# A change to a kernel

A Trainium2 kernel in raw Bass. Each change is traced through the code before it is run; then its result is given, and at the end why.

## The inputs

The reference program's inputs, by name, type and shape:

~~~text
x: float32 [16, 128, 128]
cond_1024: float32 [16, 128]
L0_cond_Wx: float32 [128, 512]
L0_cond_Wh: float32 [128, 512]
L0_cond_b: float32 [512]
L0_attn_Wq: float32 [128, 16, 64]
L0_attn_Wkv_down: float32 [128, 32]
L0_attn_Wk_up: float32 [32, 16, 64]
L0_attn_Wv_up: float32 [32, 16, 64]
L0_attn_Wout: float32 [16, 64, 128]
L0_cond2_Wz: float32 [256, 128]
L0_cond2_bz: float32 [128]
L0_cond2_Wr: float32 [256, 128]
L0_cond2_br: float32 [128]
L0_cond2_Wh: float32 [256, 128]
L0_cond2_bh: float32 [128]
L0_cond2_Wp: float32 [128, 128]
L0_cond2_bp: float32 [128]
L0_ffn_gate_w: float32 [8, 128]
L0_ffn_w1: float32 [8, 128, 512]
L0_ffn_b1: float32 [8, 512]
L0_ffn_w2: float32 [8, 512, 128]
L0_ffn_b2: float32 [8, 128]
~~~

## The kernel

This version passes the check below. Parts that the changes do not touch are left out, as marked.

~~~python
import numpy as np
import concourse.bass as bass
from concourse import mybir
from contextlib import ExitStack
B, T, D = 16, 128, 128
H, HD, LD = 16, 64, 32
E, F = 8, 512
GS = 8
TOK = GS * B
NG = T // GS
TB = 8
NBLK = T // TB
HQ = 4
HG = H // HQ
NU = B // 4
FC = F // 128
NEG = -1.0e30
SH = 256.0
SW = 256.0
SP = SH * SW
W1_STEP = (17, 18, 19, 20, 21, 22, 23, 25)
LAG = 18
LAST = T + LAG
O_S, O_T, O_V, O_P = 2, 4, 5, 9
WARM_END = 30
FOLDS = (3, 4, 5, 6)
NHID = 8
STEPS = LAST + 8
TILES = [[0]] + [[2 * m - 1, 2 * m] for m in range(1, 7)] + [[13], [14], [15]]
NVIS = len(TILES)
UPS_ONE = (0, 0, 1, 1, 2, 2, 3, 3)
UPS_TWO = (30, 31, 32, 33, 38, 39, 40, 41)
FIRST_UP = {0: 30, 7: LAST - 8, 8: LAST - 4, 9: LAST}
DOWNS_TWO = ((34, "A", 0, 0), (34, "B", 0, 1), (35, "A", 1, 0), (35, "B", 1, 1), (36, "A", 2, 0), (36, "B", 2, 1),
             (37, "B", 3, 0), (38, "B", 3, 1), (42, "A", 4, 0), (42, "B", 4, 1), (43, "A", 5, 0), (43, "B", 5, 1),
             (44, "A", 6, 0), (44, "B", 6, 1), (45, "B", 7, 0), (46, "B", 7, 1))
DOWNS_FIRST = ((34, "A"), (34, "B"), (35, "A"), (35, "B"), (36, "A"), (36, "B"), (37, "B"), (38, "B"))
def unit_at(k, o):
    q, u = divmod(k - o, TB)
    return NU * (q - 1) + u if u < NU and 1 <= q <= NBLK else None
def period_at(k):
    q, r = divmod(k - O_P, TB)
    return q - 1 if r == 0 and 1 <= q <= NBLK else None
def latents_at(k):
    return k // GS - 1 if k % GS == 0 and GS <= k <= T else None
def visit_of(i):
    return [(m, tiles.index(i)) for m, tiles in enumerate(TILES) if i in tiles][0]
def route_stages(i):
    at = GS * i + (26 if i < NG - 1 else 25)
    return (at, at + 1, at + 2, at + 3, at + 3) if i > 12 else (at, at + 1, at + 6, at + 8, at + 8)
def down_bank(k, slot):
    return "Y" if slot == "B" else "C" if k % TB in (2, 3) and k < LAST else "V"
def up_tasks():
    tasks = {}
    for m, tiles in enumerate(TILES):
        for e in range(E):
            if len(tiles) == 1:
                tasks.setdefault((FIRST_UP[m] + UPS_ONE[e], e % 2), []).append((m, e, (0, 1, 2, 3)))
            else:
                for half in range(2):
                    tasks.setdefault((2 * TB * m + UPS_TWO[e], half), []).append((m, e, (2 * half, 2 * half + 1)))
    return tasks
# ... lines 63 to 75 left out
ROUTES, FIRST, SOFT, PICK, GATES = ({route_stages(i)[n]: i for i in range(NG)} for n in range(5))
UPS = up_tasks()
UP_NO, GELUS = {}, {}
# ... lines 79 to 82 left out
DOWN_AT = down_groups()
ORDER = {}
for _at in sorted(DOWN_AT):
    for _d in DOWN_AT[_at]:
        ORDER[_d] = len(ORDER)
def gelus_before(k, half=None):
    done = [GELUS[(m, e, h)] for (at, h), ups in UPS.items() if at < k and half in (None, h) for m, e, c in ups]
    return max(done, default=0)
def gelus_of(m, e):
    return max(n for (vm, ve, h), n in GELUS.items() if (vm, ve) == (m, e))
def downs_before(k, bank):
    return max([ORDER[d] + 1 for (at, slot), ds in DOWN_AT.items() if down_bank(at, slot) == bank and at < k for d in ds], default=0)
def count(at, upto):
    return len([k for k in range(upto) if at(k) is not None])
TO_GELU = [k for k, half in UPS if half == 0 and (k - 1, 0) not in UPS]
TO_EXP = [TB + O_S] + [k + 2 for k, half in UPS if half == 0 and (k + 1, 0) not in UPS and k < T]
def startup_fill(k):
    return 0 if k in FOLDS else 2
def slots_used(m, tg):
    return len([n for n in range(m) if n % 3 == m % 3 and tg < len(TILES[n])])
def build(nc, a, out):
# ... lines 104 to 106 left out
    ALU = mybir.AluOpType
    ACT = mybir.ActivationFunctionType
    AX = mybir.AxisListType
    ctx = ExitStack()
    with ctx:
        def sb(name, shape, dt=f32):
            return ctx.enter_context(nc.sbuf_tensor(name, shape, dt))
        def pb(name, shape, dt=f32):
            return ctx.enter_context(nc.psum_tensor(name, shape, dt))
        def sem(name):
            return ctx.enter_context(nc.semaphore(name))
# ... lines 118 to 126 left out
        b1 = sb("b1", [128, E, FC])
        b2 = sb("b2", [128, E * D])
        b2P = sb("b2P", [128, E * D], bf16)
# ... lines 130 to 149 left out
        tri = sb("tri", [128, E, E])
        w1 = sb("w1", [128, E, F])
        w1hi = sb("w1hi", [128, E, F], f16)
        w1lo = sb("w1lo", [128, E, F], f16)
        w2 = sb("w2", [128, E, FC, D])
# ... lines 155 to 181 left out
        P = sb("P", [128, 2, 4, 128])
# ... lines 183 to 186 left out
        OT = sb("OT", [128, 2, NU, 4, 32])
# ... lines 188 to 213 left out
        loaded_b = sem("loaded_b")
        loaded_i = sem("loaded_i")
        set_gbias = sem("set_gbias")
        loaded_w = sem("loaded_w")
        loaded_lx = sem("loaded_lx")
        loaded_h = sem("loaded_h")
        loaded_x0 = sem("loaded_x0")
        loaded_x = sem("loaded_x")
        loaded_fold = sem("loaded_fold")
        loaded_att = sem("loaded_att")
        loaded_gru = sem("loaded_gru")
        loaded_b2 = sem("loaded_b2")
        loaded_moe = sem("loaded_moe")
        cleared = sem("cleared")
        set_still = sem("set_still")
        set_bias = sem("set_bias")
        set_ind = sem("set_ind")
        set_hi = sem("set_hi")
        set_lo = sem("set_lo")
        set_lwx = sem("set_lwx")
        fold_qk = sem("fold_qk")
        fold_vo = sem("fold_vo")
        set_qk = sem("set_qk")
        set_qklo = sem("set_qklo")
        set_kvd = sem("set_kvd")
        set_vo = sem("set_vo")
        set_mask = sem("set_mask")
        set_gru = sem("set_gru")
        set_b2 = sem("set_b2")
        set_ones = sem("set_ones")
        set_b2lo = sem("set_b2lo")
# ... lines 245 to 298 left out
        block = ctx.enter_context(nc.Block())
        def whole(t):
            return t[tuple(slice(None) for _ in t.shape)]
        GATE = (slice(0, 3), slice(3, 4))
        HALVES = (0.5, 1.0)
        NCLEAR = 12
        PARTS = (0, 64, 96)
        def S_of(L, n):
            return (pS if n % 2 else pH[0])[:, :].rearrange("p (j t) -> p j t", j=4)[:, :, 0:L]
        V_ = pV[:, 0:256].rearrange("p (j c) -> p j c", j=4)
        def seq(t, p):
            return t[:, :].rearrange("p (t b) -> p t b", b=B)[:, TB * p:TB * (p + 1), :].rearrange("p t b -> p b t")
        def bank_of(k, slot):
            return {"Y": pY, "C": pC, "V": pV}[down_bank(k, slot)]
        def keys(p):
            return TB * (p + 1)
        @block.sync
        def _(sp):
            sp.dma_start(whole(lWh), a["lWh"]).then_inc(loaded_w, 16)
            sp.dma_start(whole(lWx), a["lWx"]).then_inc(loaded_lx, 16)
            sp.wait_ge(cleared, 2)
            for q in PARTS:
                sp.dma_start(bias[q:q + 4, :, :], a["bias"]).then_inc(loaded_b, 16)
                sp.dma_start(gscale[q:q + 4, :], a["gscale"]).then_inc(loaded_b, 16)
            for t, name in ((WqT, "WqT"), (WkT, "WkT"), (WvT, "WvT"), (Wout, "Wout")):
                sp.dma_start(t, a[name]).then_inc(loaded_fold, 16)
            sp.dma_start(whole(Wkvd), a["Wkvd"].unsqueeze(1).to_broadcast([128, HQ, LD])).then_inc(loaded_att, 16)
            for t, name in ((ident, "ident"), (mask32, "mask")):
                sp.dma_start(whole(t), a[name]).then_inc(loaded_att, 16)
            for t, name in ((gWh, "gWh"), (gWx, "gWx"), (gWp, "gWp"), (gateW, "gateW")):
                sp.dma_start(whole(t), a[name]).then_inc(loaded_gru, 16)
            sp.wait_ge(cleared, 5)
            for q in PARTS:
                sp.dma_start(b2[q:q + 1, :], a["b2"].rearrange("(o e) d -> o (e d)", o=1)).then_inc(loaded_b2, 16)
            for t, name in ((w1, "w1"), (tri, "tri"), (b1, "b1"), (w2, "w2")):
                sp.dma_start(whole(t), a[name]).then_inc(loaded_moe, 16)
            def spread_queries(n):
                p, u = divmod(n, NU)
                if u == 0:
                    sp.wait_ge(q_lo, p + 1)
                if n == 0:
                    sp.wait_ge(cleared, NCLEAR)
                if n >= 2:
                    sp.wait_ge(s_mm, n - 1)
                for q in range(HQ):
                    r = slice(32 * q, 32 * q + 32)
                    sp.dma_start(qbd[r, n % 2, :, :, q, :].rearrange("p j l c -> p (j l) c"),
                                 qh[r, p % 2, 4 * u:4 * u + 4, :, :, :].rearrange("p b l g t -> p (b l) (g t)")).then_inc(qbd_done[n % 2], 16)
            def store(i):
                m, tg = visit_of(i)
                sp.wait_ge(acc_done, ORDER[(m, E - 1, tg)] + 1)
                row = (2 + i) * TOK
                sp.dma_start(out[row:row + TOK, :], acc[:, m % 3, tg, :]).then_inc(stored[2 * (m % 3) + tg], 16)
            for k in range(STEPS + 2):
                n = unit_at(k, O_S)
# ... lines 354 to 361 left out
            for m in range(NVIS - 3, NVIS):
                for tg in range(2):
                    used = slots_used(m, tg) + (tg < len(TILES[m]))
                    if used:
                        sp.wait_ge(stored[2 * (m % 3) + tg], 16 * used)
        @block.gpsimd
        def _(pool):
            pool.memset(whole(bias), 0.0).then_inc(cleared, 1)
            pool.memset(whole(gscale), 0.0).then_inc(cleared, 1)
            pool.memset(whole(ind32), 0.0).then_inc(cleared, 1)
            pool.memset(whole(lT), 0.0).then_inc(cleared, 1)
            pool.memset(whole(b2), 0.0).then_inc(cleared, 1)
            pool.memset(whole(P), 0.0).then_inc(cleared, 1)
            pool.memset(whole(qbd), 0.0).then_inc(cleared, 1)
            pool.wait_ge(loaded_i, 3 * 16)
            pool.tensor_copy(whole(ind), whole(ind32)).then_inc(set_ind, 1)
            pool.wait_ge(set_bias, 6)
            pool.memset(whole(lathi), 0.0).then_inc(cleared, 1)
            pool.memset(whole(latlo), 0.0).then_inc(cleared, 1)
            pool.memset(latNhi[:, :, LD:LD + 1], 1.0).then_inc(cleared, 1)
            pool.memset(latNlo[:, :, LD:LD + 1], 0.0).then_inc(cleared, 1)
            pool.memset(g8[:, T + 1, :], SH / 2).then_inc(cleared, 1)
            assert NCLEAR == 12
            pool.memset(whole(onesP), 0.0).then_inc(set_ones, 1)
            pool.wait_ge(set_ones, 1)
            for q in PARTS:
                pool.memset(onesP[q:q + 1, :], 1.0).then_inc(set_ones, 1)
            pool.wait_ge(set_ones, 4)
            def split_latents(G):
                c = slice(GS * G, GS * G + GS)
                pool.wait_ge(lat_done, G + 1)
                pool.tensor_copy(lathi[:, :, c], latT[:, :, c]).then_inc(lat_split, 1)
                pool.wait_ge(lat_split, 2 * G + 1)
                pool.tensor_tensor(latlo[:, :, c], latT[:, :, c], lathi[:, :, c], ALU.subtract).then_inc(lat_split, 1)
                pool.wait_ge(lat_split, 2 * G + 2)
            def rank_experts(n):
                e, g = eq[:, n % 2, :, :], gt[:, n % 2, :, :]
                pool.wait_ge(r_cmp, 2 * n + 1)
                pool.tensor_tensor(e, e, tri[:, :, :], ALU.mult).then_inc(r_rank, 1)
                pool.wait_ge(r_cmp, 2 * n + 2)
                pool.wait_ge(r_rank, 2 * n + 1)
                pool.tensor_tensor(g, g, e, ALU.add).then_inc(r_rank, 1)
                pool.wait_ge(r_rank, 2 * n + 2)
# ... lines 405 to 410 left out
        def _(pe):
            def mm(o, lhsT, rhs, start=False, stop=True):
                return nc.tensor.matmul(o, lhsT=lhsT, rhs=rhs, start=start, stop=stop, skip_group_check=True)
            def flat(t):
                return t.rearrange("p a b -> p (a b)")
            def keep_warm(k, n):
                if k == 8:
                    pe.wait_ge(set_vo, 1)
                for _ in range(n):
                    mm((pY if k < 8 else pH[1])[:, :], still[:, 0:128], still[:, :], start=True)
            def l_fill(G):
                if G:
                    pe.wait_ge(l_tanh, GS * G)
                mm(pL[:, :, :, :].rearrange("p g s b -> p (g s b)"), biasP[:, 0, :], ind[:, :], start=True)
                if G == 0:
                    pe.wait_ge(set_lwx, 2)
                    pe.wait_ge(loaded_x0, 16)
                if G == 1:
                    pe.wait_ge(loaded_x, 16)
                for g in range(4):
                    mm(pL[:, g, :, :].rearrange("p s b -> p (s b)"), lWx[:, g, :], xT[:, G * TOK:(G + 1) * TOK])
            def l_step(t):
                s = t % GS
                if t:
                    pe.wait_ge(l_hi, t)
                for g in range(4):
                    mm(pL[:, g, s, :], lWhi[:, g, :], hhi[:, t, :])
                    mm(pL[:, g, s, :], lWlo[:, g, :], hhi[:, t, :])
                if t:
                    pe.wait_ge(l_lo, t)
                for g in range(4):
                    last = mm(pL[:, g, s, :], lWhi[:, g, :], hlo[:, t, :])
                last.then_inc(l_gates, 1)
            def lat_q(G, k):
                hi, lo = (flat(t[:, GS * G + 1:GS * G + GS + 1, :]) for t in (hhi, hlo))
                pe.wait_ge(l_lo, GS * G + GS)
                if G == 0:
                    pe.wait_ge(set_kvd, 2)
# ... lines 449 to 455 left out
                M = pY[:, 3 * TOK:4 * TOK]
# ... lines 457 to 467 left out
            def scores(n, k):
                p, u = divmod(n, NU)
                L, S4 = keys(p), S_of(keys(p), n)
                if n == 0:
                    pe.wait_ge(set_mask, 2)
                pe.wait_ge(lat_split, 2 * (p + 1))
                pe.wait_ge(qbd_done[n % 2], 16 * HQ * (n // 2 + 1))
                if n >= 2:
                    pe.wait_ge(exp_done, 4 * (n - 1))
                if n % 2:
                    if count(period_at, k):
                        pe.wait_ge(x1_done, count(period_at, k))
                elif gelus_before(k, 0):
                    pe.wait_ge(gelu, gelus_before(k, 0))
                mm(S4[:, :, L - TB:L], ident16[:, :], cmask[:, :, :], start=True)
                for j in range(4):
                    b = 4 * u + j
                    S = S4[:, j, :]
                    mm(S, flat(qbd[:, n % 2, j, 0, :, :]), lathi[:, b, 0:L])
                    mm(S, flat(qbd[:, n % 2, j, 0, :, :]), latlo[:, b, 0:L])
                    last = mm(S, flat(qbd[:, n % 2, j, 1, :, :]), lathi[:, b, 0:L])
                last.then_inc(s_mm, 1)
            def turn_probs(n, k):
                pe.wait_ge(exp_done, 4 * (n + 1))
                pe.wait_ge(q_lo, n // NU + 1)
                if n:
                    pe.wait_ge(pt_split, n)
                if downs_before(k, "C"):
                    pe.wait_ge(acc_done, downs_before(k, "C"))
                for j in range(4):
                    last = nc.tensor.transpose(pC[:, 128 * j:128 * (j + 1)], P[:, n % 2, j, :], ident[:, :])
                last.then_inc(pt_mm, 1)
            def copied(k):
                routed = len([j for j in ROUTES if j < k])
                if routed:
                    pe.wait_ge(r_copy, 2 * routed)
            def values(n, k):
                p, u = divmod(n, NU)
                pe.wait_ge(pt_split, n + 1)
                pe.wait_ge(latn_done, 2 * (p + 1))
                if n:
                    pe.wait_ge(on_done, n)
                if downs_before(k, "V"):
                    pe.wait_ge(acc_done, downs_before(k, "V"))
                copied(k)
                for j in range(4):
                    b = 4 * u + j
                    mm(V_[:, j, 0:LD + 1], PThi[:, n % 2, j, :], latNhi[:, b, :], start=(j == 0))
                    mm(V_[:, j, 0:LD + 1], PThi[:, n % 2, j, :], latNlo[:, b, :])
                    last = mm(V_[:, j, 0:LD + 1], PTlo[:, n % 2, j, :], latNhi[:, b, :])
                last.then_inc(o_mm, 1)
            def project(p):
                pe.wait_ge(ot_done, NU * (p + 1))
                if p == 0:
                    pe.wait_ge(set_vo, 1)
                else:
                    pe.wait_ge(x1_done, p)
                pe.wait_ge(exp_done, 4 * NU * (p + 1))
                for g in range(HG):
                    o = OT[:, p % 2, :, :, TB * g:TB * (g + 1)].rearrange("p u j t -> p (u j) t")
                    last = mm(pS[:, 0:TOK], Wvo[:, g, :], o, start=(g == 0))
                last.then_inc(proj_mm, 1)
            def g_fill(G):
                if G == 0:
                    pe.wait_ge(set_gru, 8)
                    pe.wait_ge(set_gbias, 6)
                else:
                    pe.wait_ge(g_c, GS * G)
                pe.wait_ge(x1_done, G + 1)
                mm(pG[:, :, :, :].rearrange("p g s b -> p (g s b)"), biasP[:, 1, :], ind[:, :], start=True)
                for g in range(3):
                    mm(pG[:, g, :, :].rearrange("p s b -> p (s b)"), gWx[:, g, :], x1T[:, G * TOK:(G + 1) * TOK])
# ... lines 540 to 554 left out
            def g_candidate(t):
                pe.wait_ge(g_rh, t + 1)
                W = gW1 if t % 4 == 0 else gW2
                mm(pG[:, 2, t % GS, :], W[:, 2, :], gRZ[:, 0, :]).then_inc(g_cand, 1)
            def g_propagate(t):
                pe.wait_ge(g_h, t + 1)
                mm(pG[:, 3, (t + 1) % GS, :], gWp[:, :], g8[:, t, :]).then_inc(g_prop, 1)
            def route_x(n, k):
                pe.wait_ge(g_h, GS * (n + 1))
                copied(k)
                pe.wait_ge(on_done, count(lambda j: unit_at(j, O_V), k + 1))
                if downs_before(k + 1, "V"):
                    pe.wait_ge(acc_done, downs_before(k + 1, "V"))
                mm(pV[:, 256:256 + E], flat(g8[:, GS * n:GS * (n + 1), :]), gateW[:, :], start=True)
                nc.tensor.transpose(pV[:, 384:512], x1T[:, n * TOK:(n + 1) * TOK], ident[:, :]).then_inc(r_mm, 1)
            def expert_up(m, e, half, chunks, k):
# ... lines 571 to 573 left out
                W = len(tiles) * TOK
                pe.wait_ge(g_lo, GS * (tiles[-1] + 1))
                if gelus_before(k, half):
                    pe.wait_ge(gelu, gelus_before(k, half))
                if half == 0 and count(lambda j: unit_at(j, O_S), k):
                    pe.wait_ge(exp_done, 4 * count(lambda j: unit_at(j, O_S), k - 1))
# ... lines 580 to 586 left out
            def experts_down(k, slot):
                for at, (m, e, tg) in enumerate(DOWN_AT[(k, slot)]):
                    n = ORDER[(m, e, tg)]
                    pe.wait_ge(gelu, gelus_of(m, e))
                    if n == 0:
                        pe.wait_ge(set_b2, 6)
                        pe.wait_ge(set_ones, 4)
                    if at == 0:
# ... lines 595 to 604 left out
                    Y = bank_of(k, slot)[:, D * at:D * (at + 1)]
# ... lines 606 to 609 left out
            pe.wait_ge(set_still, 1)
            keep_warm(0, 20)
            pe.wait_ge(set_bias, 6)
            pe.wait_ge(set_ind, 1)
            l_fill(0)
            pe.wait_ge(set_hi, 3)
            pe.wait_ge(set_lo, 2)
            for k in range(STEPS):
                t, g = k, k - LAG
                prop = 0 <= g < T - 1 and g % 4 == 3
                if 0 <= g < T:
                    g_step(g)
                if t < LAG:
                    l_step(t)
                    keep_warm(k, startup_fill(k))
                if unit_at(k, O_T) is not None:
                    turn_probs(unit_at(k, O_T), k)
                if unit_at(k, O_V) is not None:
                    values(unit_at(k, O_V), k)
                elif LAG <= k < WARM_END:
                    keep_warm(k, 4)
                if period_at(k) is not None:
                    project(period_at(k))
                if latents_at(k) is not None:
                    lat_q(latents_at(k), k)
                if (k, "A") in DOWN_AT:
                    experts_down(k, "A")
                if 0 <= g < T:
                    g_candidate(g)
                if LAG <= t < T:
                    l_step(t)
                for m, e, chunks in UPS.get((k, 0), []):
                    expert_up(m, e, 0, chunks, k)
                if (g + 1) % GS == 0 and 0 <= g + 1 < T:
# ... lines 644 to 649 left out
                if prop:
                    g_propagate(g)
                if t % GS == GS - 1 and t + 1 < T:
                    l_fill((t + 1) // GS)
                for m, e, chunks in UPS.get((k, 1), []):
                    expert_up(m, e, 1, chunks, k)
                if k in ROUTES:
                    route_x(ROUTES[k], k)
                if k in (3, 4):
                    pe.wait_ge(loaded_fold, 4 * 16)
                    for h in range(8 * (k - 3), 8 * (k - 2)):
                        last = mm(pH[0][:, LD * h:LD * (h + 1)], WqT[:, h, :], WkT[:, h, :], start=(h % 8 == 0))
                    last.then_inc(fold_qk, 1)
                if k in (5, 6):
                    for h in range(8 * (k - 5), 8 * (k - 4)):
                        q, hg = h % HQ, h // HQ
                        last = mm(pH[1][32 * q:32 * q + 32, D * hg:D * (hg + 1)], WvT[:, h, :], Wout[:, h, :], start=True)
                    last.then_inc(fold_vo, 1)
                if k < WARM_END:
                    keep_warm(k, startup_fill(k))
                if unit_at(k, O_S) is not None:
                    scores(unit_at(k, O_S), k)
                if k < LAG:
                    keep_warm(k, startup_fill(k))
        @block.scalar
        def _(act):
            A = nc.scalar.activation
            act.dma_start(whole(h0T), a["h0T"]).then_inc(loaded_h, 16)
            act.dma_start(xT[:, 0:TOK], a["xT"][:, 0:TOK]).then_inc(loaded_x0, 16)
            act.wait_ge(cleared, 3)
            for q in PARTS:
                act.dma_start(ind32[q:q + 4, :], a["ind"][0:4, :]).then_inc(loaded_i, 16)
            act.wait_ge(loaded_w, 16)
            for g, half in zip(GATE, HALVES):
                A(lWhi[:, g, :], lWh[:, g, :], ACT.Copy, scale=half * SW).then_inc(set_hi, 1)
            act.wait_ge(loaded_h, 16)
            A(hhi[:, 0, :], h0T[:, :], ACT.Copy, scale=SH).then_inc(set_hi, 1)
            act.wait_ge(loaded_lx, 16)
            for g, half in zip(GATE, HALVES):
                A(lWx[:, g, :], lWx[:, g, :], ACT.Copy, scale=half * SP).then_inc(set_lwx, 1)
            act.dma_start(xT[:, TOK:], a["xT"][:, TOK:]).then_inc(loaded_x, 16)
            act.wait_ge(cleared, 4)
            act.wait_ge(set_still, 1)
            def setup(k):
                if k == 4:
                    act.wait_ge(loaded_att, 3 * 16)
                    A(Wkvdhi[:, :], Wkvd[:, :, :].rearrange("p q c -> p (q c)"), ACT.Copy, scale=SW).then_inc(set_kvd, 1)
                    A(ident16[:, :], ident[:, :], ACT.Copy).then_inc(set_mask, 1)
                if k == 6:
                    act.wait_ge(fold_qk, 2)
                    A(Wqkhi[:, :], pH[0][:, :], ACT.Copy, scale=SW / HD ** 0.5).then_inc(set_qk, 1)
                if k == 7:
                    act.wait_ge(fold_vo, 2)
                    A(Wvo[:, :, :].rearrange("p g d -> p (g d)"), pH[1][:, :], ACT.Copy).then_inc(set_vo, 1)
                if k == 9:
                    act.wait_ge(loaded_gru, 4 * 16)
                    A(gW1[:, :, :], gWh[:, :, :], ACT.Copy, scale=0.5 * SP).then_inc(set_gru, 1)
                if k == 10:
                    A(gW2[:, :, :], gWh[:, :, :], ACT.Copy, scale=0.5 * SW).then_inc(set_gru, 1)
                if k == 13:
                    A(gWx[:, 0:2, :], gWx[:, 0:2, :], ACT.Copy, scale=0.5 * SP).then_inc(set_gru, 1)
                    A(gWx[:, 2, :], gWx[:, 2, :], ACT.Copy, scale=SP).then_inc(set_gru, 1)
                if k == 15:
                    A(gWp[:, :], gWp[:, :], ACT.Copy, scale=SW).then_inc(set_gru, 1)
                    A(gateW[:, :], gateW[:, :], ACT.Copy, scale=1.0 / SH).then_inc(set_gru, 1)
                    act.wait_ge(set_gru, 2)
                    A(gWhi[:, :, :], gW2[:, 0:2, :], ACT.Copy).then_inc(set_gru, 1)
                if k in (26, 27):
                    c = slice(512 * (k - 26), 512 * (k - 25))
                    act.wait_ge(loaded_b2, 3 * 16)
                    A(b2P[:, c], b2[:, c], ACT.Copy).then_inc(set_b2, 1)
                if k in (28, 29):
                    c = slice(512 * (k - 28), 512 * (k - 27))
                    act.wait_ge(set_b2lo, k - 27)
                    A(b2P[64:128, c], b2[64:128, c], ACT.Copy).then_inc(set_b2, 1)
                if k in (30, 31):
                    c = slice(512 * (k - 30), 512 * (k - 29))
                    act.wait_ge(set_b2lo, k - 27)
                    A(b2P[96:128, c], b2[96:128, c], ACT.Copy).then_inc(set_b2, 1)
                if k in W1_STEP:
                    e = W1_STEP.index(k)
                    act.wait_ge(loaded_moe, 4 * 16)
                    A(w1hi[:, e, :], w1[:, e, :], ACT.Copy, scale=SW).then_inc(set_w1hi, 1)
                if k == 12:
                    act.wait_ge(loaded_h, 16)
                    A(gp, h0T[:, :], ACT.Copy).then_inc(g_p, 1)
            def q_copy(p):
                act.wait_ge(q_mm, p + 1)
                if p >= 2:
                    for half in range(2):
                        act.wait_ge(qbd_done[half], 16 * HQ * NU // 2 * (p - 1))
                A(qh[:, p % 2, :, 0, :, :], pC[:, :].rearrange("p (g s b) -> p b g s", g=HG, b=B),
                  ACT.Copy, scale=1.0 / SP).then_inc(q_hi, 1)
            def exps(n):
                L = keys(n // NU)
                act.wait_ge(mx_done, n + 1)
                if n == 0:
                    act.wait_ge(cleared, NCLEAR)
                if n >= 2:
                    act.wait_ge(pt_mm, n - 1)
                for j in range(4):
                    A(P[:, n % 2, j, 0:L], S_of(L, n)[:, j, :], ACT.Exp, bias=mx[:, n % 2, j:j + 1]).then_inc(exp_done, 1)
            def pt_copy(n):
                act.wait_ge(pt_mm, n + 1)
                if n >= 2:
                    act.wait_ge(o_mm, n - 1)
                A(PThi[:, n % 2, :, :].rearrange("p j q -> p (j q)"), pC[:, :], ACT.Copy, scale=SH).then_inc(pt_done, 1)
            def activate(m, e, half, chunks):
                n = UP_NO[(m, e, half)]
                act.wait_ge(up_mm, n + 1)
                if n == 0:
                    act.wait_ge(loaded_moe, 4 * 16)
                if m:
                    act.wait_ge(down_mm, max(ORDER[(m - 1, e, tg)] for tg in range(len(TILES[m - 1]))) + 1)
                W = TOK * len(TILES[m])
                for at, c in enumerate(chunks):
                    A(hid[:, e % NHID, c, 0:W], pH[half][:, W * at:W * (at + 1)], ACT.Gelu,
                      bias=b1[:, e, c:c + 1], scale=1.0 / SP).then_inc(gelu, 1)
            for k in range(STEPS):
                t, g = k, k - LAG
                if 0 <= g < T:
                    act.wait_ge(g_rz, g + 1)
                    A(gT[:, :, :], pG[:, 0:2, g % GS, :], ACT.Tanh, scale=1.0 / SP).then_inc(g_tanh, 1)
                if k >= LAG:
                    setup(k)
                if k in TO_EXP:
                    A(spare[:, 1:2], still[:, 0:1], ACT.Exp)
                for m, e, chunks in UPS.get((k - 1, 0), []):
                    activate(m, e, 0, chunks)
                if k % TB == 0:
# ... lines 780 to 784 left out
                if 0 <= g < T:
                    act.wait_ge(g_cand, g + 1)
                    A(gC[:, :], pG[:, 2, g % GS, :], ACT.Tanh, scale=1.0 / SP).then_inc(g_c, 1)
                if t < T:
                    act.wait_ge(l_gates, t + 1)
                    A(lT[:, 0:4, :], pL[:, :, t % GS, :], ACT.Tanh, scale=1.0 / SP).then_inc(l_tanh, 1)
                if unit_at(k, O_T) is not None and not early and k >= LAG:
                    pt_copy(unit_at(k, O_T))
# ... lines 793 to 797 left out
                if 0 <= g < T - 1 and g % 4 == 3:
                    act.wait_ge(g_prop, g // 4 + 1)
                    A(gp, pG[:, 3, (g + 1) % GS, :], ACT.Tanh, scale=1.0 / SP).then_inc(g_p, 1)
                if t < T:
                    act.wait_ge(l_c, t + 1)
# ... lines 803 to 818 left out
        def _(dve):
            V = nc.vector
            V.memset(whole(still), 0.0).then_inc(set_still, 1)
            V.memset(latNhi[:, :, 0:LD], 0.0)
            V.memset(latNlo[:, :, 0:LD], 0.0)
            def split_bias(n, at):
# ... lines 825 to 832 left out
                else:
                    q = (64, 96)[at // 2 - 1]
                    dve.wait_ge(done, at)
                    V.tensor_tensor(P32[q:128, :], P32[q:128, :], Pq[q:128, :], ALU.subtract).then_inc(done, 1)
            dve.wait_ge(set_hi, 3)
            for g, half in zip(GATE, HALVES):
                last = V.scalar_tensor_tensor(lWlo[:, g, :], lWh[:, g, :], half * SW, lWhi[:, g, :], ALU.mult, ALU.subtract)
            last.then_inc(set_lo, 1)
            V.scalar_tensor_tensor(hlo[:, 0, :], h0T[:, :], SH, hhi[:, 0, :], ALU.mult, ALU.subtract).then_inc(set_lo, 1)
            dve.wait_ge(loaded_b, 6 * 16)
            for at in range(6):
                split_bias(0, at)
            def setup(k):
                if k < 6:
                    split_bias(1, k)
                if k == 7:
                    dve.wait_ge(set_kvd, 1)
                    V.scalar_tensor_tensor(Wkvdlo[:, :], Wkvd[:, :, :].rearrange("p q c -> p (q c)"), SW, Wkvdhi[:, :],
                                           ALU.mult, ALU.subtract).then_inc(set_kvd, 1)
                    dve.wait_ge(set_qk, 1)
                    V.scalar_tensor_tensor(Wqklo[:, :], pH[0][:, :], SW / HD ** 0.5, Wqkhi[:, :],
                                           ALU.mult, ALU.subtract).then_inc(set_qklo, 1)
                if k == 16:
                    dve.wait_ge(set_gru, 7)
                    V.tensor_tensor(gWlo[:, :, :], gW2[:, 0:2, :], gWhi[:, :, :], ALU.subtract).then_inc(set_gru, 1)
                if k == 8:
                    V.tensor_copy(cmask[:, :, :], mask32[:, :].unsqueeze(1).to_broadcast([128, 4, TB])).then_inc(set_mask, 1)
            def lat_copy(G):
                dve.wait_ge(lat_mm, G + 1)
                if G == 0:
                    dve.wait_ge(cleared, NCLEAR)
                V.tensor_scalar(latT[:, :, GS * G:GS * G + GS], pY[:, 3 * TOK:4 * TOK].rearrange("p (s b) -> p b s", b=B),
                                1.0 / SP, None, ALU.mult).then_inc(lat_done, 1)
            def q_rest(p):
                dve.wait_ge(q_hi, p + 1)
                V.scalar_tensor_tensor(qh[:, p % 2, :, 1, :, :],
                                       pC[:, :].rearrange("p (g s b) -> p b g s", g=HG, b=B), 1.0 / SP,
                                       qh[:, p % 2, :, 0, :, :], ALU.mult, ALU.subtract).then_inc(q_lo, 1)
            def turn_latents(p, whole_t, turned):
                j = p // 4
                rows = slice(32 * j, 32 * j + 32)
                dve.wait_ge(lat_split, 2 * (p + 1))
                if p:
                    dve.wait_ge(o_mm, NU * p)
                V.transpose(turned[rows, :, 0:LD], whole_t[rows, :, 32 * j:32 * j + 32]).then_inc(latn_done, 1)
            def maximum(n):
                dve.wait_ge(s_mm, n + 1)
                if n >= 2:
                    dve.wait_ge(exp_done, 4 * (n - 1))
                V.tensor_reduce(mx[:, n % 2, :], S_of(keys(n // NU), n), AX.X, ALU.max, negate=True).then_inc(mx_done, 1)
            def pt_rest(n):
                dve.wait_ge(pt_done, n + 1)
                if n >= 2:
                    dve.wait_ge(o_mm, n - 1)
                V.scalar_tensor_tensor(PTlo[:, n % 2, :, :].rearrange("p j q -> p (j q)"), pC[:, :], SH,
                                       PThi[:, n % 2, :, :].rearrange("p j q -> p (j q)"), ALU.mult, ALU.subtract).then_inc(pt_split, 1)
            def invert(n):
                dve.wait_ge(o_mm, n + 1)
                V.reciprocal(rs[:, :].unsqueeze(2), V_[:, :, LD:LD + 1]).then_inc(rs_done, 1)
            def normalise(n):
                dve.wait_ge(rs_done, n + 1)
                V.tensor_tensor(On[:, :, :], V_[:, :, 0:LD], rs[:, :].unsqueeze(2).to_broadcast([128, 4, LD]),
                                ALU.mult).then_inc(on_done, 1)
            def turn_values(n):
                p, u = divmod(n, NU)
                dve.wait_ge(on_done, n + 1)
                if p >= 2:
                    dve.wait_ge(proj_mm, p - 1)
                V.transpose(OT[:, p % 2, u, :, :], On[:, :, :]).then_inc(ot_done, 1)
            def add_x(p):
                dve.wait_ge(proj_mm, p + 1)
                if p == 0:
                    dve.wait_ge(loaded_x, 16)
                    dve.wait_ge(loaded_x0, 16)
                V.tensor_tensor(seq(x1T, p), pS[:, 0:TOK].rearrange("p (b t) -> p b t", b=B), seq(xT, p),
                                ALU.add).then_inc(x1_done, 1)
            def route_copy(n):
                m, tg = visit_of(n)
                h = n % 2
                dve.wait_ge(r_mm, n + 1)
                V.tensor_scalar(lg[:, h, :], pV[:, 256:256 + E], 0.5, None, ALU.mult).then_inc(r_copy, 1)
                if slots_used(m, tg):
                    dve.wait_ge(stored[2 * (m % 3) + tg], 16 * slots_used(m, tg))
                V.tensor_copy(acc[:, m % 3, tg, :], pV[:, 384:512]).then_inc(r_copy, 1)
            def route_first(n):
                h, at = n % 2, 10 * (n // 2)
                dve.wait_ge(r_copy, 2 * n + 1)
                V.tensor_reduce(lmax[:, h, :], lg[:, h, :], AX.X, ALU.max, negate=True).then_inc(route[h], 1)
                li, lj = lg[:, h, :].unsqueeze(2).to_broadcast([128, E, E]), lg[:, h, :].unsqueeze(1).to_broadcast([128, E, E])
                V.tensor_tensor(eq[:, h, :, :], lj, li, ALU.is_equal).then_inc(r_cmp, 1)
                V.tensor_tensor(gt[:, h, :, :], lj, li, ALU.is_gt).then_inc(r_cmp, 1)
            def route_soft(n):
                h, at = n % 2, 10 * (n // 2)
                dve.wait_ge(r_th, n + 1)
                V.tensor_scalar(den[:, h, :], th[:, h, :], -1.0, 1.0, ALU.mult, ALU.add).then_inc(route[h], 1)
                dve.wait_ge(route[h], at + 2)
                V.reciprocal(den[:, h, :], den[:, h, :]).then_inc(route[h], 1)
                dve.wait_ge(route[h], at + 3)
                V.scalar_tensor_tensor(ex[:, h, :], th[:, h, :], 1.0, den[:, h, :], ALU.add, ALU.mult).then_inc(route[h], 1)
            def route_pick(n):
                h, at = n % 2, 10 * (n // 2)
                dve.wait_ge(route[h], at + 4)
                V.tensor_reduce(sums[:, h, 0:1], ex[:, h, :], AX.X, ALU.add).then_inc(route[h], 1)
                dve.wait_ge(r_rank, 2 * n + 2)
                V.tensor_reduce(rank[:, h, :], gt[:, h, :, :], AX.X, ALU.add).then_inc(r_ranked, 1)
                dve.wait_ge(r_ranked, n + 1)
                V.scalar_tensor_tensor(picked[:, h, :], rank[:, h, :], 2.0, ex[:, h, :], ALU.is_lt, ALU.mult).then_inc(route[h], 1)
                dve.wait_ge(route[h], at + 6)
                V.tensor_reduce(sums[:, h, 1:2], picked[:, h, :], AX.X, ALU.add).then_inc(route[h], 1)
            def route_gates(n):
                m, tg = visit_of(n)
                h, at = n % 2, 10 * (n // 2)
                dve.wait_ge(route[h], at + 7)
                V.scalar_tensor_tensor(sums[:, h, 2:3], sums[:, h, 0:1], 1.0e-9, sums[:, h, 1:2], ALU.mult, ALU.add).then_inc(route[h], 1)
                dve.wait_ge(route[h], at + 8)
                V.reciprocal(sums[:, h, 3:4], sums[:, h, 2:3]).then_inc(route[h], 1)
                dve.wait_ge(route[h], at + 9)
                V.tensor_scalar(gates[:, m % 3, tg, :], picked[:, h, :], sums[:, h, 3:4], None, ALU.mult).then_inc(route[h], 1)
            def combine(k, slot):
                dve.wait_ge(down_mm, ORDER[DOWN_AT[(k, slot)][-1]] + 1)
                for at, (m, e, tg) in enumerate(DOWN_AT[(k, slot)]):
                    if e == 0:
                        i = TILES[m][tg]
                        dve.wait_ge(route[i % 2], 10 * (i // 2 + 1))
                        dve.wait_ge(r_copy, 2 * (i + 1))
                    else:
                        dve.wait_ge(acc_done, ORDER[(m, e - 1, tg)] + 1)
                    V.scalar_tensor_tensor(acc[:, m % 3, tg, :], bank_of(k, slot)[:, D * at:D * (at + 1)], gates[:, m % 3, tg, e:e + 1],
                                           acc[:, m % 3, tg, :], ALU.mult, ALU.add).then_inc(acc_done, 1)
            def between(k):
                if unit_at(k, O_T) is not None:
                    pt_rest(unit_at(k, O_T))
                if unit_at(k, O_V) is not None:
                    normalise(unit_at(k, O_V))
                    turn_values(unit_at(k, O_V))
                if k in GATES:
                    route_gates(GATES[k])
                if (k, "A") in DOWN_AT:
                    combine(k, "A")
                if k in FIRST:
                    route_first(FIRST[k])
                if k in SOFT and SOFT[k] > 12:
                    route_soft(SOFT[k])
                if k % TB == 1 and TB < k <= T + 1:
                    turn_latents(k // TB - 1, lathi, latNhi)
                if k % TB == 2 and TB < k <= T + 2:
                    turn_latents(k // TB - 1, latlo, latNlo)
            def setup_late(k):
                if k in (27, 28):
                    c = slice(512 * (k - 27), 512 * (k - 26))
                    dve.wait_ge(set_b2, k - 26)
                    V.tensor_tensor(b2[64:128, c], b2[64:128, c], b2P[64:128, c], ALU.subtract).then_inc(set_b2lo, 1)
                if k in (29, 30):
                    c = slice(512 * (k - 29), 512 * (k - 28))
                    dve.wait_ge(set_b2, k - 26)
                    V.tensor_tensor(b2[96:128, c], b2[96:128, c], b2P[96:128, c], ALU.subtract).then_inc(set_b2lo, 1)
                if k - 1 in W1_STEP:
                    e = W1_STEP.index(k - 1)
                    dve.wait_ge(set_w1hi, e + 1)
                    V.scalar_tensor_tensor(w1lo[:, e, :], w1[:, e, :], SW, w1hi[:, e, :], ALU.mult, ALU.subtract).then_inc(set_w1, 1)
            def after_latents(k):
                setup_late(k)
                if latents_at(k) is not None:
                    lat_copy(latents_at(k))
                if latents_at(k - 1) is not None:
                    q_rest(latents_at(k - 1))
                if period_at(k) is not None:
                    add_x(period_at(k))
            for k in range(STEPS):
                t, g = k, k - LAG
                if 0 <= g < T:
                    at = T if g % 4 == 0 else g - 1
                    prev, last = g8[:, at, :], T + 1
                    dve.wait_ge(g_tanh, g + 1)
# ... lines 1007 to 1019 left out
                if 0 <= g < T:
# ... lines 1021 to 1026 left out
                    dve.wait_ge(g_h, g + 1)
                    V.tensor_tensor(glo[:, g, :], g8[:, g, :], ghi[:, g, :], ALU.subtract).then_inc(g_lo, 1)
                if t < T:
                    dve.wait_ge(l_tanh, t + 1)
# ... lines 1031 to 1034 left out
                if t < T:
                    dve.wait_ge(l_mul, t + 1)
                    V.scalar_tensor_tensor(lT[:, 4, :], lP[:, 1, :], 0.5, lP[:, 0, :], ALU.mult, ALU.add).then_inc(l_c, 1)
                if k >= LAG:
                    between(k)
                if t < T:
                    dve.wait_ge(l_tc, t + 1)
                    V.tensor_tensor(hhi[:, t + 1, :], oK[:, :], lC[:, :], ALU.mult).then_inc(l_hi, 1)
                    V.tensor_tensor(hfull[:, :], oK[:, :], lC[:, :], ALU.mult).then_inc(l_h, 1)
                    dve.wait_ge(l_h, t + 1)
                    V.tensor_tensor(hlo[:, t + 1, :], hfull[:, :], hhi[:, t + 1, :], ALU.subtract).then_inc(l_lo, 1)
                if k < LAG:
                    after_latents(k)
                    between(k)
                setup(k)
                if k in ROUTES:
                    route_copy(ROUTES[k])
            combine(STEPS - 1, "B")
def kernel(**inputs):
    import concourse.bacc as _bacc
    from concourse.bass_utils import run_bass_kernel_spmd as _run
    x = {k: np.asarray(v) for k, v in inputs.items()}
    wq = x["L0_attn_Wq"]
    gz, gr, gh = x["L0_cond2_Wz"], x["L0_cond2_Wr"], x["L0_cond2_Wh"]
    q = np.arange(128) % TB
    cols = np.arange(4 * TOK) // TOK
    arrays = {
# ... lines 1062 to 1089 left out
    for name, v in arrays.items():
        v = np.ascontiguousarray(v)
        given[f"in_{name}"] = v
        aps[name] = nc.dram_tensor(f"in_{name}", v.shape, mybir.dt.from_np(v.dtype), kind="ExternalInput").ap()
    out = nc.dram_tensor("out", ((NG + 2) * TOK, D), mybir.dt.float32, kind="ExternalOutput").ap()
# ... lines 1095 to 1099 left out
~~~

## The check

Each version is built for the chip and then run in the instruction-level simulator with its race detector on. The run must end, and the outputs must be finite and agree with the reference within bounds. A version can fail by a data race, a semaphore race, a deadlock, NaN or inf, wrong values, a read of memory that it has not written, or a refusal by the build. The simulator fills memory that was never written with NaN and refuses most reads of bytes that still belong to an earlier tile. The race detector takes semaphore waits and drains, with what follows from them, as order. Queue order serves between TensorE's matmuls and transposes, except in the row-tile case below; on another engine it does not order a compute instruction's write after an earlier compute instruction's read, whatever the distance. It also counts as data races, when nothing orders them, two engines on one PSUM bank and 32-partition quadrant, reads included; two matmuls from different row tiles of one tiling mode into one bank and quadrant; and two Pool instructions in which different Q7 cores both read or both write the same 16 partitions, the cores being counted from each operand's start partition. A wait on an engine's compute instruction covers its earlier compute instructions. Most reads of SBUF or PSUM bytes last written under another tensor's name are refused, padding included.

## Change 1, to the kernel above

~~~diff
--- before.py
+++ after.py
@@ -18,7 +18,10 @@
 SH = 256.0
 SW = 256.0
 SP = SH * SW
-W1_STEP = (17, 18, 19, 20, 21, 22, 23, 25)
+W1_HI = {17: (0,), 18: (1,), 19: (2, 3), 24: (4,), 25: (5,), 26: (6,), 27: (7,)}
+W1_LO = {18: (0,), 19: (1, 2), 24: (3, 4), 26: (5, 6), 27: (7,)}
+B2_HI = {9: (0, 0), 10: (0, 1), 11: (64, 0), 16: (64, 1), 17: (96, 0), 25: (96, 1)}
+B2_LO = {10: (64, 0), 11: (64, 1), 12: (96, 0), 17: (96, 1)}
 LAG = 18
 LAST = T + LAG
 O_S, O_T, O_V, O_P = 2, 4, 5, 9
@@ -223,6 +226,7 @@
         loaded_att = sem("loaded_att")
         loaded_gru = sem("loaded_gru")
         loaded_b2 = sem("loaded_b2")
+        loaded_w1 = sem("loaded_w1")
         loaded_moe = sem("loaded_moe")
         cleared = sem("cleared")
         set_still = sem("set_still")
@@ -330,7 +334,8 @@
             sp.wait_ge(cleared, 5)
             for q in PARTS:
                 sp.dma_start(b2[q:q + 1, :], a["b2"].rearrange("(o e) d -> o (e d)", o=1)).then_inc(loaded_b2, 16)
-            for t, name in ((w1, "w1"), (tri, "tri"), (b1, "b1"), (w2, "w2")):
+            sp.dma_start(whole(w1), a["w1"]).then_inc(loaded_w1, 16)
+            for t, name in ((tri, "tri"), (b1, "b1"), (w2, "w2")):
                 sp.dma_start(whole(t), a[name]).then_inc(loaded_moe, 16)
             def spread_queries(n):
                 p, u = divmod(n, NU)
@@ -623,6 +628,8 @@
                     l_step(t)
                     keep_warm(k, startup_fill(k))
                 if unit_at(k, O_T) is not None:
+                    if LAG <= k < WARM_END:
+                        keep_warm(k, 2)
                     turn_probs(unit_at(k, O_T), k)
                 if unit_at(k, O_V) is not None:
                     values(unit_at(k, O_V), k)
@@ -665,7 +672,7 @@
                         q, hg = h % HQ, h // HQ
                         last = mm(pH[1][32 * q:32 * q + 32, D * hg:D * (hg + 1)], WvT[:, h, :], Wout[:, h, :], start=True)
                     last.then_inc(fold_vo, 1)
-                if k < WARM_END:
+                if k < WARM_END and not (LAG <= k and t % GS == GS - 1):
                     keep_warm(k, startup_fill(k))
                 if unit_at(k, O_S) is not None:
                     scores(unit_at(k, O_S), k)
@@ -701,10 +708,10 @@
                 if k == 7:
                     act.wait_ge(fold_vo, 2)
                     A(Wvo[:, :, :].rearrange("p g d -> p (g d)"), pH[1][:, :], ACT.Copy).then_inc(set_vo, 1)
-                if k == 9:
+                if k == 5:
                     act.wait_ge(loaded_gru, 4 * 16)
                     A(gW1[:, :, :], gWh[:, :, :], ACT.Copy, scale=0.5 * SP).then_inc(set_gru, 1)
-                if k == 10:
+                if k == 8:
                     A(gW2[:, :, :], gWh[:, :, :], ACT.Copy, scale=0.5 * SW).then_inc(set_gru, 1)
                 if k == 13:
                     A(gWx[:, 0:2, :], gWx[:, 0:2, :], ACT.Copy, scale=0.5 * SP).then_inc(set_gru, 1)
@@ -714,21 +721,16 @@
                     A(gateW[:, :], gateW[:, :], ACT.Copy, scale=1.0 / SH).then_inc(set_gru, 1)
                     act.wait_ge(set_gru, 2)
                     A(gWhi[:, :, :], gW2[:, 0:2, :], ACT.Copy).then_inc(set_gru, 1)
-                if k in (26, 27):
-                    c = slice(512 * (k - 26), 512 * (k - 25))
-                    act.wait_ge(loaded_b2, 3 * 16)
-                    A(b2P[:, c], b2[:, c], ACT.Copy).then_inc(set_b2, 1)
-                if k in (28, 29):
-                    c = slice(512 * (k - 28), 512 * (k - 27))
-                    act.wait_ge(set_b2lo, k - 27)
-                    A(b2P[64:128, c], b2[64:128, c], ACT.Copy).then_inc(set_b2, 1)
-                if k in (30, 31):
-                    c = slice(512 * (k - 30), 512 * (k - 29))
-                    act.wait_ge(set_b2lo, k - 27)
-                    A(b2P[96:128, c], b2[96:128, c], ACT.Copy).then_inc(set_b2, 1)
-                if k in W1_STEP:
-                    e = W1_STEP.index(k)
-                    act.wait_ge(loaded_moe, 4 * 16)
+                if k in B2_HI:
+                    q, half = B2_HI[k]
+                    c = slice(512 * half, 512 * (half + 1))
+                    if q == 0:
+                        act.wait_ge(loaded_b2, 3 * 16)
+                    else:
+                        act.wait_ge(set_b2lo, PARTS[1:].index(q) * 2 + half + 1)
+                    A(b2P[q:128, c], b2[q:128, c], ACT.Copy).then_inc(set_b2, 1)
+                for e in W1_HI.get(k, ()):
+                    act.wait_ge(loaded_w1, 16)
                     A(w1hi[:, e, :], w1[:, e, :], ACT.Copy, scale=SW).then_inc(set_w1hi, 1)
                 if k == 12:
                     act.wait_ge(loaded_h, 16)
@@ -758,7 +760,7 @@
                 n = UP_NO[(m, e, half)]
                 act.wait_ge(up_mm, n + 1)
                 if n == 0:
-                    act.wait_ge(loaded_moe, 4 * 16)
+                    act.wait_ge(loaded_moe, 3 * 16)
                 if m:
                     act.wait_ge(down_mm, max(ORDER[(m - 1, e, tg)] for tg in range(len(TILES[m - 1]))) + 1)
                 W = TOK * len(TILES[m])
@@ -978,16 +980,12 @@
                 if k % TB == 2 and TB < k <= T + 2:
                     turn_latents(k // TB - 1, latlo, latNlo)
             def setup_late(k):
-                if k in (27, 28):
-                    c = slice(512 * (k - 27), 512 * (k - 26))
-                    dve.wait_ge(set_b2, k - 26)
-                    V.tensor_tensor(b2[64:128, c], b2[64:128, c], b2P[64:128, c], ALU.subtract).then_inc(set_b2lo, 1)
-                if k in (29, 30):
-                    c = slice(512 * (k - 29), 512 * (k - 28))
-                    dve.wait_ge(set_b2, k - 26)
-                    V.tensor_tensor(b2[96:128, c], b2[96:128, c], b2P[96:128, c], ALU.subtract).then_inc(set_b2lo, 1)
-                if k - 1 in W1_STEP:
-                    e = W1_STEP.index(k - 1)
+                if k in B2_LO:
+                    q, half = B2_LO[k]
+                    c = slice(512 * half, 512 * (half + 1))
+                    dve.wait_ge(set_b2, (PARTS.index(q) - 1) * 2 + half + 1)
+                    V.tensor_tensor(b2[q:128, c], b2[q:128, c], b2P[q:128, c], ALU.subtract).then_inc(set_b2lo, 1)
+                for e in W1_LO.get(k, ()):
                     dve.wait_ge(set_w1hi, e + 1)
                     V.scalar_tensor_tensor(w1lo[:, e, :], w1[:, e, :], SW, w1hi[:, e, :], ALU.mult, ALU.subtract).then_inc(set_w1, 1)
             def after_latents(k):
~~~

### Trace

1. Hunks in order.
 - Constants: `W1_STEP` goes; `W1_HI`, `W1_LO`, `B2_HI`, `B2_LO` give steps for w1hi, w1lo, b2P and b2.
 - New semaphore `loaded_w1`.
 - SP: the w1 DMA now increments `loaded_w1`; tri, b1 and w2 keep `loaded_moe`, total 48 instead of 64.
 - PE: two warm matmuls before `turn_probs` for 18 <= k < 30 (pH[1]).
 - PE: a late `keep_warm` is skipped when k >= 18 and t % 8 == 7.
 - ACT: gW1 moves from k=9 to 5, gW2 from 10 to 8 (`set_gru`).
 - ACT: b2P copies by `B2_HI` (`set_b2`, `set_b2lo`); w1hi by `W1_HI`, waiting on `loaded_w1`.
 - ACT `activate`: `loaded_moe` wait is 48.
 - DVE `setup_late`: b2 by `B2_LO`, w1lo by `W1_LO`.

2. b2 chain, by count. ACT k=9 (0,0) waits `loaded_b2` 48 and makes `set_b2` 1; k=10 (0,1) makes 2. DVE k=10 (64,0) waits `set_b2` (1-1)*2+0+1 = 1 and makes `set_b2lo` 1; k=11 (64,1) waits 2, makes 2. ACT k=11 (64,0) waits `set_b2lo` 0*2+0+1 = 1, makes `set_b2` 3. DVE k=12 (96,0) waits (2-1)*2+0+1 = 3, makes lo 3. ACT k=16 (64,1) waits lo 2, makes 4. DVE k=17 (96,1) waits 4, makes lo 4. ACT k=17 (96,0) waits lo 3, makes 5; k=25 (96,1) waits lo 4, makes 6. PE waits `pe.wait_ge(set_b2, 6)`, which is reached.

3. Are the in-place accesses of that chain ordered? ACT k=11 overwrites b2P[64:128, 0:512], which DVE k=10 read; lo >= 1 orders it. DVE k=12 rewrites b2[96:128, 0:512], which ACT k=11 read; set_b2 >= 3 orders it, and also orders it after DVE's own write at k=10. The second half goes the same way: ACT 10, DVE 11, ACT 16, DVE 17, ACT 25. Each wait is met by a step already past on the other engine, so there is no cycle. Start partitions 0, 64 and 96 are those of the old code.

4. w1hi and w1lo. ACT produces e = 0..7 in order at 17, 18, 19, 19, 24, 25, 26, 27. DVE consumes 0 at 18, 1 and 2 at 19, 3 and 4 at 24, 5 and 6 at 26, 7 at 27. DVE k=19 waits `set_w1hi` 3, which ACT makes at the same k=19. Can that lock? For k >= LAG, ACT runs `setup(k)` right after the gT tanh, whose wait is `g_rz`; the w1 copies there wait only on `loaded_w1`. The k=25 setup also waits lo 4, from DVE k=17. DVE first waits `g_tanh` of the same step, which ACT gives before `setup(k)`. The exact place of `after_latents` for k >= LAG is left out; no ACT setup wait needs DVE's step-k work after `g_rz`. All eight are done at k=27, before the first up at k=30.

5. gW1 and gW2. `set_gru` becomes 1 at k=5, 2 at k=8, 3 and 4 at 13, then 5, 6, wait 2, 7 at 15, and DVE makes 8 at 16. `loaded_gru` 64 precedes the first read, and SP reaches those four DMAs after only `cleared` 2. PE's `set_gru` 8 still holds.

6. Warm matmuls. `unit_at(k, 4)` within 18..29 gives k = 20..23, 28 and 29. `keep_warm` writes pH[1] there. ACT's copy of pH[1] into Wvo is behind `pe.wait_ge(set_vo, 1)` at k=8; scores use pS or pH[0]; experts first use pH[1] at k=30, later on the same PE queue. No other engine touches that bank in the window. The skipped warm-up at k=23 has no reader.

7. Waits that the split removes. The old w1 copies waited `loaded_moe` 64, so passing ACT k=17 meant w1, tri, b1 and w2 had all landed. DVE inherited this through `set_w1hi`, and everyone waiting on later DVE work inherited it too. Now w1hi waits only on `loaded_w1`. Who still proves tri, b1 and w2?
 - b1: ACT `activate` waits `loaded_moe` 48 at n == 0, before its first read. Covered.
 - w2: PE downs wait on `gelu`, which comes after that wait. Covered, as far as the printed lines show.
 - tri: Pool reads it in `pool.tensor_tensor(e, e, tri[:, :, :], ALU.mult)`, after `pool.wait_ge(r_cmp, 2 * n + 1)`. That needs following.

8. tri, first trip. `route_stages(0)` has at = 26, giving (26, 27, 32, 34, 34), so `route_first(0)` runs at DVE k=27 and raises `r_cmp` to 1. Pool then multiplies by tri. What had DVE waited on by then? Among others `set_w1hi`, `set_b2`, `r_copy`, `s_mm` (in `maximum`) and the recurrent chain. ACT's first printed wait on `loaded_moe` is in `activate` for `UPS` at k=30, which ACT runs at k=31 through `UPS.get((k - 1, 0), [])`. It follows ACT's k=27 work and the events behind `r_cmp` 1, so nothing carries it back to Pool.

9. Could another path order it? Pool's printed waits are `loaded_i`, `set_bias`, `set_ones`, `lat_done`, `lat_split`, `r_cmp` and `r_rank`. The Pool loop (lines 405 to 410) is left out; six lines must also hold the loop, the two calls and the next engine's decorator, and the diff alters none of them. An unchanged Pool wait for 64 there would hang instead, but nothing printed suggests one.
 SP issues tri after w1, and query spreads follow on the same SP queue and are waited for through `qbd_done`. Does that imply tri has landed? The Trainium skill's DMA page says completion is not FIFO per issuing engine and that only the full semaphore count means all of a DMA's data landed. `loaded_w1` at 16 says nothing about tri, issued after it. The tri DMA write and the Pool read are therefore unordered.

10. Is the semaphore count itself sound? Three DMAs of 16 make 48, and the only printed waiter asks for the full 48, so no partial count is used. `expert_up` and `experts_down` are partly left out and the diff changes no wait in them.

11. Weighing. The b2 chain, the w1 steps, the gW moves and the warm matmuls close. The open fault is tri: before the change, Pool's read was ordered by loaded_moe 64 → set_w1hi → DVE → r_cmp; now the first link is gone. In time the load probably lands long before k=27, so values may be right, but the order is not proven by any wait. The forecast is a data race on tri between SP's load and Pool's first `rank_experts`. The remaining doubt is whether an unseen wait, or the detector's handling of a DMA queue, supplies the order.

Verdict before the run: it fails with a data race (chance of passing: 20 in 100).

### Result

The version passed the check. It also gave the right result on a Trainium2 chip.

## Why change 1 passed

A near version failed with a data race:

~~~text
RaceCondition: Single-core race (core 0)
READ(b2) without proper synchronization with prior op WRITE(b2) which is DVE instruction #91, but this READ is only synchronized with DVE instructions through #89.
Prior Instruction I-12073 : DVE TensorTensor wait:S[set_b2]>=1 out=[dt.float32@b2_set+65536:[[1024, 64], [1, 512]]] in=[dt.float32@b2_set+65536:[[1024, 64], [1, 512]], dt.bfloat16@b2P_set+65536:[[1024, 64], [1, 512]]] op=AluOpType.subtract  update:S[set_b2lo]++1
[cut]
~~~

From that version to this one:

~~~diff
--- before.py
+++ after.py
@@ -1045,5 +1045,4 @@
                     after_latents(k)
                     between(k)
-                    setup_late(k)
                 setup(k)
                 if k in ROUTES:
~~~

The most exposed place is `tri`. `rank_experts` no longer inherits order from a full `loaded_moe` wait. What probably closes it for the checker is the full `qbd_done` count of the later query DMAs on the same SP queue: by the DMA page each SDMA engine's increment lands after its earlier writes. SP issues `tri` before any `spread_queries`. PE waits `pe.wait_ge(qbd_done[n % 2], ...)`, DVE's `maximum` waits on `s_mm`, and only later does `route_first(0)` raise `r_cmp` for Pool. No message confirms this path. The Trainium skill's DMA page says that completion is not FIFO per issuing engine and that sharing a queue does not replace a wait on the first DMA's own semaphore, so on the chip this order should not be relied on, although the chip run was right.

The b2 chain holds because each `B2_LO` entry runs once. For `k < LAG`, `after_latents(k)` already calls `setup_late(k)`. The near version called `setup_late(k)` again, so each subtract at those steps ran twice. The message gives a DVE write of `b2` from partition 64, waiting `set_b2` >= 1: the (64, 0) entry. The reader is DVE's own repeat of `V.tensor_tensor(b2[q:128, c], ...)`, which reads `b2` in place. DVE's wait on `l_h` covers its instructions through #89 (`hfull`) and leaves the first subtract, #91, unordered before the repeat. Subtracting twice would also spoil the values (not run).

The trace in hindsight. Step 9 went wrong. It found the `qbd_done` path, then dropped it: "The tri DMA write and the Pool read are therefore unordered." It took it that the full count of a later DMA on the same queue never covers an earlier one. The check states only that a wait on an engine's compute instruction covers its earlier compute instructions; for DMAs the skill's page says that each SDMA engine's increment lands after its earlier writes. The printed chain from `tri`, through the later query DMAs, `s_mm` and `maximum`, to `r_cmp` would have shown an order by that, if the query DMAs use the same SDMA engines. As a chip concern the step agrees with the skill page.

Step 3 recounts correctly, but never asked how often `setup_late` runs per step, which is what the near version broke. The printed `if k < LAG:` block and `after_latents` show one call there. Step 4 names only k=19 as a same-step dependence; DVE at 24, 26 and 27 also waits for `set_w1hi` 5, 7 and 8 made by ACT in that step. Its argument, that those copies wait only on `loaded_w1`, covers them too.

To carry over. When a change splits a DMA semaphore, follow each load to its reader, since a later DMA's wait may cover it only if that DMA is on the same queue, uses the same SDMA engines and is waited for in full. When setup with counted waits is moved to earlier steps, count how often its function is called per step.
